# Deeper row buffering for the gathers of the routed-expert phase

A Trainium2 kernel in raw Bass, reviewed for correctness before it was run.

## The reference

~~~python
import numpy as np
import jax
import jax.numpy as jnp
def _softmax(x, axis=-1):
    return jax.nn.softmax(x, axis=axis)
def _gelu(x):
    return jax.nn.gelu(x, approximate=True)
def _silu(x):
    return jax.nn.silu(x)
def _sigmoid(x):
    return jax.nn.sigmoid(x)
def _layernorm(x, axis=-1, eps=1e-05):
    m = jnp.mean(x, axis=axis, keepdims=True)
    v = jnp.var(x, axis=axis, keepdims=True)
    return (x - m) / jnp.sqrt(v + eps)
def _scatter_add(tgt, idx, src, axis=0):
    return tgt.at[idx].add(src)
def _segment_sum(src, seg, n):
    return jax.ops.segment_sum(src, seg, n)
kernel_name = 'mk_decoder_preln_d1_seqx_r4_457c2c'
def setup_inputs(seed: int=0):
    np.random.seed(seed)
    _w = jnp.asarray
    def _rec_inputs():
        import jax
        import jax.numpy as jnp
        _rk = jax.random.key(seed)
        x = -0.000125 + 0.9999 * jax.random.normal(jax.random.fold_in(_rk, 1), (4, 512, 512), jnp.float32)
        _lenS = 512 - jax.random.randint(jax.random.fold_in(_rk, 7), (4,), 0, max(1, 512 // 4) + 1, jnp.int32)
        _lenS2 = 512 - jax.random.randint(jax.random.fold_in(_rk, 8), (4,), 0, max(1, 512 // 4) + 1, jnp.int32)
        itok_BxS_13_99985 = jax.random.randint(jax.random.fold_in(_rk, 11), (4, 512), 13, 99986, jnp.int32)
        _ctx_2048P = jax.random.normal(jax.random.fold_in(_rk, 12), (4, 16, 512), jnp.float32)
        _ctx_2048c = jax.random.dirichlet(jax.random.fold_in(_rk, 512), 0.3 * jnp.ones((16,), jnp.float32), (4, 512))
        _ctx_2048t = jnp.einsum('bsk,bkd->bsd', _ctx_2048c, _ctx_2048P)
        _ctx_2048t = _ctx_2048t * jax.lax.rsqrt(jnp.mean(jnp.square(_ctx_2048t)) + 1e-12) * 0.953939
        ctx_2048 = 6.82029e-06 + 0.0200006 * (_ctx_2048t + 0.3 * jax.random.normal(jax.random.fold_in(_rk, 612), (4, 512, 512), jnp.float32))
        return (x, itok_BxS_13_99985, ctx_2048)
    x, itok_BxS_13_99985, ctx_2048 = _rec_inputs()
    def _L0_attn_setup():
        import jax, jax.numpy as jnp
        import numpy as np
        B, N, DIM = (2, 512, 512)
        H, DH = (16, 128)
        SOFTCAP = 50.0
        SCALE = DH ** (-0.5)
        key = jax.random.key(seed)
        k1, k2, k3, k4 = jax.random.split(key, 4)
        s = 1.0 / np.sqrt(DIM)
        x = jax.random.normal(k1, (B, N, DIM), dtype=jnp.float32)
        w_qkv = jax.random.normal(k2, (DIM, 3 * H * DH), dtype=jnp.float32) * s
        w_gates = jax.random.normal(k3, (DIM, H), dtype=jnp.float32) * s
        w_out = jax.random.normal(k4, (H * DH, DIM), dtype=jnp.float32) * s
        return {'x': x, 'w_qkv': w_qkv, 'w_gates': w_gates, 'w_out': w_out}
    _L0_attn_all = _L0_attn_setup()
    _L0_attn_in = {k: v for k, v in _L0_attn_all.items() if k in ('w_qkv', 'w_gates', 'w_out')}
    del _L0_attn_all
    def _L0_xattn_setup():
        import jax, jax.numpy as jnp
        import numpy as np
        B, S, D = (4, 1024, 512)
        E = 4
        F = 2048 // E
        VOCAB = 25000
        key = jax.random.key(seed)
        k1, k2, k3, k4, k5 = jax.random.split(key, 5)
        hidden_states = jax.random.normal(k1, (B, S, D), dtype=jnp.float32)
        token_ids = jax.random.randint(k2, (B, S), 0, VOCAB, dtype=jnp.int64)
        Wg = jax.random.normal(k3, (E, F, D), dtype=jnp.float32) * 0.02
        Wu = jax.random.normal(k4, (E, F, D), dtype=jnp.float32) * 0.02
        Wd = jax.random.normal(k5, (E, D, F), dtype=jnp.float32) * 0.02
        return {'hidden_states': hidden_states, 'token_ids': token_ids, 'Wg': Wg, 'Wu': Wu, 'Wd': Wd}
    _L0_xattn_all = _L0_xattn_setup()
    _L0_xattn_in = {k: v for k, v in _L0_xattn_all.items() if k in ()}
    del _L0_xattn_all
    def _L0_ffn_setup():
        import jax, jax.numpy as jnp
        import numpy as np
        H = 512
        I = 352
        E = 8
        TOP_K = 2
        N_SHARED = 2
        I_SH = I * N_SHARED
        NORM_TOPK = True
        def _moe_forward(hidden_states, gate_w, expert_gate, expert_up, expert_down, shared_gate, shared_up, shared_down):
            bsz, seq_len, hdim = hidden_states.shape
            x = hidden_states.reshape(-1, hdim)
            logits = x @ gate_w.T
            probs = jax.nn.softmax(logits, axis=-1)
            routing_weights, selected = jax.lax.top_k(probs, TOP_K)
            if NORM_TOPK:
                routing_weights = routing_weights / (routing_weights.sum(axis=-1, keepdims=True) + 1e-20)
            combine = jnp.sum(jax.nn.one_hot(selected, E, dtype=routing_weights.dtype) * routing_weights[..., None], axis=1)
            g_sh = x @ shared_gate.T
            u_sh = x @ shared_up.T
            out = jax.nn.silu(g_sh) * u_sh @ shared_down.T
            g = jnp.einsum('nh,eih->nei', x, expert_gate)
            u = jnp.einsum('nh,eih->nei', x, expert_up)
            y = jnp.einsum('nei,ehi->neh', jax.nn.silu(g) * u, expert_down)
            out = out + jnp.einsum('neh,ne->nh', y, combine)
            return out.reshape(bsz, seq_len, hdim)
        key = jax.random.key(seed)
        ks = jax.random.split(key, 8)
        s = 0.02
        return {'hidden_states': jax.random.normal(ks[0], (1, 256, H), dtype=jnp.float32), 'gate_w': jax.random.normal(ks[1], (E, H), dtype=jnp.float32) * s, 'expert_gate': jax.random.normal(ks[2], (E, I, H), dtype=jnp.float32) * s, 'expert_up': jax.random.normal(ks[3], (E, I, H), dtype=jnp.float32) * s, 'expert_down': jax.random.normal(ks[4], (E, H, I), dtype=jnp.float32) * s, 'shared_gate': jax.random.normal(ks[5], (I_SH, H), dtype=jnp.float32) * s, 'shared_up': jax.random.normal(ks[6], (I_SH, H), dtype=jnp.float32) * s, 'shared_down': jax.random.normal(ks[7], (H, I_SH), dtype=jnp.float32) * s}
    _L0_ffn_all = _L0_ffn_setup()
    _L0_ffn_in = {k: v for k, v in _L0_ffn_all.items() if k in ('gate_w', 'expert_gate', 'expert_up', 'expert_down', 'shared_gate', 'shared_up', 'shared_down')}
    del _L0_ffn_all
    return {'x': x, 'itok_BxS_13_99985': itok_BxS_13_99985, 'ctx_2048': ctx_2048, 'L0_attn_w_qkv': _L0_attn_in['w_qkv'], 'L0_attn_w_gates': _L0_attn_in['w_gates'], 'L0_attn_w_out': _L0_attn_in['w_out'], 'L0_ffn_gate_w': _L0_ffn_in['gate_w'], 'L0_ffn_expert_gate': _L0_ffn_in['expert_gate'], 'L0_ffn_expert_up': _L0_ffn_in['expert_up'], 'L0_ffn_expert_down': _L0_ffn_in['expert_down'], 'L0_ffn_shared_gate': _L0_ffn_in['shared_gate'], 'L0_ffn_shared_up': _L0_ffn_in['shared_up'], 'L0_ffn_shared_down': _L0_ffn_in['shared_down']}
def reference(x, itok_BxS_13_99985, ctx_2048, L0_attn_w_qkv, L0_attn_w_gates, L0_attn_w_out, L0_ffn_gate_w, L0_ffn_expert_gate, L0_ffn_expert_up, L0_ffn_expert_down, L0_ffn_shared_gate, L0_ffn_shared_up, L0_ffn_shared_down):
    import jax
    import jax.numpy as jnp
    def _L0_attn_ref(x, w_qkv, w_gates, w_out):
        import jax, jax.numpy as jnp
        import numpy as np
        B, N, DIM = (2, 512, 512)
        H, DH = (16, 128)
        SOFTCAP = 50.0
        SCALE = DH ** (-0.5)
        b, n, _ = x.shape
        qkv = (x @ w_qkv).reshape(b, n, 3, H, DH).transpose(2, 0, 3, 1, 4)
        q, k, v = (qkv[0], qkv[1], qkv[2])
        q = q * SCALE
        sim = jnp.einsum('bhid,bhjd->bhij', q, k)
        sim = jnp.tanh(sim / SOFTCAP) * SOFTCAP
        mask_value = -jnp.finfo(sim.dtype).max
        causal_mask = jnp.triu(jnp.ones((n, n), dtype=bool), 1)
        sim = jnp.where(causal_mask, mask_value, sim)
        attn = jax.nn.softmax(sim, axis=-1)
        out = jnp.einsum('bhij,bhjd->bhid', attn, v)
        gates = jax.nn.sigmoid(x @ w_gates)
        out = out * gates.transpose(0, 2, 1)[..., None]
        out = out.transpose(0, 2, 1, 3).reshape(b, n, H * DH) @ w_out
        return out
    def _L0_xattn_ref(hidden_states, token_ids, Wg, Wu, Wd):
        import jax, jax.numpy as jnp
        import numpy as np
        B, S, D = (4, 1024, 512)
        E = 4
        F = 2048 // E
        VOCAB = 25000
        tokens_per_expert = VOCAB // E
        tid = jnp.clip(token_ids, 0, VOCAB - 1)
        expert_ids = jnp.minimum(tid // tokens_per_expert, E - 1)
        out = jnp.zeros_like(hidden_states)
        for e in range(E):
            g = jax.nn.silu(jnp.einsum('bsd,fd->bsf', hidden_states, Wg[e]))
            u = jnp.einsum('bsd,fd->bsf', hidden_states, Wu[e])
            y = jnp.einsum('bsf,df->bsd', g * u, Wd[e])
            out = jnp.where((expert_ids == e)[..., None], y, out)
        return out
    def _L0_ffn_ref(hidden_states, gate_w, expert_gate, expert_up, expert_down, shared_gate, shared_up, shared_down):
        import jax, jax.numpy as jnp
        import numpy as np
        H = 512
        I = 352
        E = 8
        TOP_K = 2
        N_SHARED = 2
        I_SH = I * N_SHARED
        NORM_TOPK = True
        def _moe_forward(hidden_states, gate_w, expert_gate, expert_up, expert_down, shared_gate, shared_up, shared_down):
            bsz, seq_len, hdim = hidden_states.shape
            x = hidden_states.reshape(-1, hdim)
            logits = x @ gate_w.T
            probs = jax.nn.softmax(logits, axis=-1)
            routing_weights, selected = jax.lax.top_k(probs, TOP_K)
            if NORM_TOPK:
                routing_weights = routing_weights / (routing_weights.sum(axis=-1, keepdims=True) + 1e-20)
            combine = jnp.sum(jax.nn.one_hot(selected, E, dtype=routing_weights.dtype) * routing_weights[..., None], axis=1)
            g_sh = x @ shared_gate.T
            u_sh = x @ shared_up.T
            out = jax.nn.silu(g_sh) * u_sh @ shared_down.T
            g = jnp.einsum('nh,eih->nei', x, expert_gate)
            u = jnp.einsum('nh,eih->nei', x, expert_up)
            y = jnp.einsum('nei,ehi->neh', jax.nn.silu(g) * u, expert_down)
            out = out + jnp.einsum('neh,ne->nh', y, combine)
            return out.reshape(bsz, seq_len, hdim)
        return _moe_forward(hidden_states, gate_w, expert_gate, expert_up, expert_down, shared_gate, shared_up, shared_down)
    x = x + _L0_attn_ref(_layernorm(x, axis=-1), L0_attn_w_qkv, L0_attn_w_gates, L0_attn_w_out)
    x = x + _L0_xattn_ref(_layernorm(x, axis=-1), itok_BxS_13_99985, ctx_2048, ctx_2048, ctx_2048)
    x = x + _L0_ffn_ref(_layernorm(x, axis=-1), L0_ffn_gate_w, L0_ffn_expert_gate, L0_ffn_expert_up, L0_ffn_expert_down, L0_ffn_shared_gate, L0_ffn_shared_up, L0_ffn_shared_down)
    return x
_drawn_inputs = setup_inputs
def setup_inputs(seed=0):
    import zlib
    import numpy as np
    out = dict(_drawn_inputs(seed))
    spreads = {}
    factors = {}
    for name, (base, spread) in spreads.items():
        noise = np.random.default_rng([zlib.crc32(name.encode()), seed]).standard_normal(out[name].shape)
        drawn = base * np.exp(spread * noise) if base else spread * noise
        out[name] = jnp.asarray(drawn.astype(out[name].dtype))
    for name, factor in factors.items():
        out[name] = (out[name] * factor).astype(out[name].dtype)
    return out
~~~

## The kernel before

This version passed the check below.

Parts that the change does not touch are left out, as marked.

~~~python
from contextlib import ExitStack
import concourse.bass as bass
from concourse import mybir
F32 = mybir.dt.float32
F32R = mybir.dt.float32r
ALU = mybir.AluOpType
ACT = mybir.ActivationFunctionType
P = 128
BATCH, SEQ, D = 4, 512, 512
T = BATCH * SEQ
KC = D // P
TILES = T // P
TB = SEQ // P
HEADS, DH = 16, 128
SOFTCAP = 50.0
SCALE = DH ** -0.5
EPS = 1e-5
PCOLS = sum(SEQ - P * j for j in range(TB))
BLOCK = 32
POFF = {0: 0, 1: SEQ, 3: 2 * SEQ - P, 2: 2 * SEQ}
VOCAB, TOKEN_EXPERTS = 25000, 4
IDS_PER_EXPERT = VOCAB // TOKEN_EXPERTS
PT = TILES // 2
XTILES = TILES + TOKEN_EXPERTS - 1
XBEFORE = (TILES - TB) - (TOKEN_EXPERTS - 1)
XEARLY = TILES - TB + TOKEN_EXPERTS
CLASSES = 3 * TOKEN_EXPERTS
FULL_STEPS = 3
EARLY_FROM, LATE_FROM = 6, 12
LATE = 3
EXPERTS, TOPK, INNER = 8, 2, 352
SHARED = 2 * INNER
ETILES = TOPK * T // P + EXPERTS - 1
ETABLE = ETILES + ETILES % 2
IC = -(-INNER // P)
SC = -(-SHARED // P)
GROUPS = HEADS // TB
U = HEADS * BATCH
CT_COLS = TOKEN_EXPERTS * KC * D
SH_COLS, SH_REST = D, SHARED - D
SH_WIDTH = 2 * D + -(-(2 * SH_REST + EXPERTS) // 64) * 64
SH_UP_COLS, SH_DOWN_COLS = KC * SH_WIDTH, SC * D
UP, DOWN = KC * 2 * INNER, IC * D
EXP_AT = CT_COLS + SH_UP_COLS + SH_DOWN_COLS
PRE_JOBS, PRE_JOB = 34, 1536
PRE_COLS = PRE_JOBS * PRE_JOB
assert PRE_COLS >= EXP_AT + EXPERTS * (UP + DOWN)
def build(nc, x, token_ids, wqk_in, wv_in, wgates, wo_in, pre, out):
    with ExitStack() as ctx:
        I32, U32 = mybir.dt.int32, mybir.dt.uint32
        SBUF0, ALIGN = 16512, 64
        OPERANDS, OPERAND_ALIGN = 192, 256
# ... lines 53 to 64 left out
        def sem(name):
            return ctx.enter_context(nc.semaphore(name))
        bank = [ctx.enter_context(nc.psum_tensor(f"bank{i}", [P, 512], F32)) for i in range(8)]
# ... lines 68 to 83 left out
        rows_at = sb.at
        rows = sb("rows", [P, TB, D])
        xT_odd = Region(rows_at)("xT_odd", [P, 2, KC, P], F32R)
        first_region = sb.at
        store = sb("store", [P, TOKEN_EXPERTS, 2, KC, D], F32R)
        ct_hi, ct_lo = store[:, :, 0], store[:, :, 1]
        xnT = [(store[:, at, 0], store[:, at, 1]) for at in (0, 2)]
        wv = store[:, 3]
        wv_hi, wv_lo = wv[:, 0], wv[:, 1]
        sb = Region(first_region)
        x3_late = sb("x3_late", [P, PT, D])
        routing_at = sb.at
        weights_at = first_region + 4 * TILES * D
        sb = Region(weights_at)
        expert_w = sb("expert_w", [P, 2, 2 * (UP + DOWN)], F32R)
        second_region = weights_at + 4 * 2 * (UP + DOWN)
        sb = Region(second_region)
        sh_up_hi = sb("sh_up_hi", [P, KC, SH_WIDTH], F32R)
        sh_up_lo = sb("sh_up_lo", [P, KC, SH_WIDTH], F32R)
        sh_down_hi = sb("sh_down_hi", [P, SC, D], F32R)
        sh_down_lo = sb("sh_down_lo", [P, SC, D], F32R)
        raw_at = sb.at
        x3_early = sb("x3_early", [P, PT, D])
        xT_hi = sb("xT_hi", [P, KC, P], F32R)
        xT_lo = sb("xT_lo", [P, KC, P], F32R)
        act_sb = sb("act_sb", [P, SHARED])
        aT_hi = sb("aT_hi", [P, SC, P], F32R)
        aT_lo = sb("aT_lo", [P, SC, P], F32R)
        assert sb.at <= nc.sbuf_usable_end
        early_acts = Region(raw_at)("early_acts", [P, LATE_FROM - 1 - EARLY_FROM, SHARED])
        mid_acts = Region(weights_at)("mid_acts", [P, EARLY_FROM - FULL_STEPS, SHARED])
        sb = Region(second_region + 4 * 2 * (UP + DOWN))
        aT_hi_late = sb("aT_hi_late", [P, SC, P], F32R)
        aT_lo_late = sb("aT_lo_late", [P, SC, P], F32R)
        assert sb.at <= second_region + 4 * 2 * KC * SH_WIDTH
        sb = Region(first_region)
        late_acts = sb("late_acts", [P, LATE, SHARED])
        aT_hi_odd = sb("aT_hi_odd", [P, SC, P], F32R)
        aT_lo_odd = sb("aT_lo_odd", [P, SC, P], F32R)
        assert sb.at <= routing_at
        sb = Region(second_region)
        place_hot = sb("place_hot", [P, TOPK * TILES, P], F32R)
        tile_hot = sb("tile_hot", [P, TOPK * TILES, ETABLE])
        tile_vals = sb("tile_vals", [P, TOPK * TILES, 3 * ETABLE], F32R)
        NE = EXPERTS * TILES
        class Routing:
            def __init__(self, name, at):
                self.region = sb = Region(at)
                self.chosen, self.running, self.ahead, self.places, self.above, self.restart = (
                    sb(f"{name}_{n}", [P, NE]) for n in ("chosen", "running", "ahead", "places", "above", "restart"))
                self.tile_of = sb(f"{name}_tile_of", [P, ETILES, EXPERTS - 1])
                self.tile_f = sb(f"{name}_tile_f", [P, ETILES])
                self.slot_f = sb(f"{name}_slot_f", [P, TILES])
                self.full, self.upto, self.base = (sb(f"{name}_{n}", [P, EXPERTS]) for n in ("full", "upto", "base"))
        by_router = Routing("by_router", routing_at)
        sb = by_router.region
        logits = sb("logits", [P, NE])
        choice = [sb(f"choice{c}", [P, NE]) for c in range(TOPK)]
        best = sb("best", [P, TILES, 8])
        best_at = sb("best_at", [P, TILES, 8], U32)
        best_f = sb("best_f", [P, TILES, TOPK])
        odd_f = sb("odd_f", [P, ETILES])
        share = sb("share", [P, TOPK, TILES])
        share_hi = sb("share_hi", [P, TOPK, TILES], F32R)
        share_lo = sb("share_lo", [P, TOPK, TILES])
        slot_e = sb("slot_e", [P, TOPK, TILES], U32)
        slot_bits = sb("slot_bits", [P, 2, TOPK * TILES], U32)
        slot_at = sb("slot_at", [P, 2, TOPK * TILES])
        ids_f = sb("ids_f", [P, 2, ETILES])
        weights_e = sb("weights_e", [P, ETILES])
        row_max = sb("row_max", [P, TILES])
        row_sum = sb("row_sum", [P, TILES])
        ids_e = sb("ids_e", [P, ETILES], U32)
        expert_e = sb("expert_e", [P, ETILES], I32)
        loads_e = sb("loads_e", [P, ETILES], I32)
        place_e = sb("place_e", [P, ETILES], I32)
        expert_end = sb("expert_end", [P, EXPERTS], I32)
        assert sb.at <= weights_at
        def x3(t):
            return x3_early[:, t, :] if t < PT else x3_late[:, t - PT, :]
        sb = Region(second_region)
        xn = rows
        causal = sb("causal", [P, 2, P])
        gate_den = sb("gate_den", [P, TILES, HEADS])
# ... lines 168 to 177 left out
        ids_ge = by_id.region("ids_ge", [P, TOKEN_EXPERTS + 1, TILES])
        class_len, class_end, class_base = (by_id.region(f"class_{n}", [P, CLASSES]) for n in ("len", "end", "base"))
        whole, past_first, past_second, step_first, step_second = (
            by_id.region(n, [P, TOKEN_EXPERTS]) for n in ("whole", "past_first", "past_second", "step_first", "step_second"))
# ... lines 182 to 203 left out
        wqk_parts = nc.dram_tensor("wqk_parts", (HEADS, 2, P, 2 * KC * DH), F32, kind="Internal").ap()
        wo_parts = nc.dram_tensor("wo_parts", (HEADS, P, 2 * D), F32, kind="Internal").ap()
        wv_parts = nc.dram_tensor("wv_parts", (GROUPS, P, 2 * KC * D), F32, kind="Internal").ap()
        pre_parts = nc.dram_tensor("pre_parts", (P, 2, PRE_COLS), F32, kind="Internal").ap()
        xn_rows = nc.dram_tensor("xn_rows", (T, D), F32, kind="Internal").ap()
        xs = nc.dram_tensor("xs", (XTILES * P, D), F32, kind="Internal").ap()
        xs_out = nc.dram_tensor("xs_out", (XTILES * P, D), F32, kind="Internal").ap()
        x3_rows = nc.dram_tensor("x3_rows", (T + P, D), F32, kind="Internal").ap()
# ... lines 212 to 224 left out
        """ + " ".join(f"{ph}_{n}" for ph in "xse" for n in ("xT_ready", "xT_hi", "xT_lo", "up", "silu", "act", "aT_ready", "aT_hi", "aT_lo", "y", "y_out"))
        names += " " + " ".join(f"{n}{j}" for n in ("x_row", "e_row", "x_y_stored") for j in range(2))
        S = {n: sem(n) for n in names.split()}
        scat = [S[f"scat{i}"] for i in range(TB)]
        gath = [S[f"gath{i}"] for i in range(PT)]
        XT, AT, YB, X_LAST = 4, 5, 7, 6
        XT_DVE = (6, 3)
        NSUMS = SEQ // BLOCK * (P // BLOCK) * TB
        sums = bank[6][:, 0:NSUMS].rearrange("p (c a j) -> p c a j", a=P // BLOCK, j=TB)
        totals = bank[6][0:BLOCK, NSUMS:NSUMS + SEQ // BLOCK]
        FIRST_ROUTED = 12
        ZTILES = 4
        NCH = {"x": KC, "s": SC, "e": IC}
        SH_BANKS = ((0, SH_COLS), (SH_COLS, SH_COLS), (2 * SH_COLS, 2 * SH_REST + EXPERTS))
        ACT_PARTS = ((0, SH_COLS), (SH_COLS, SHARED))
        HALVES = {"x": 1, "s": 2, "e": 1}
        WIDTH = {"x": D, "s": INNER, "e": INNER}
        NSTEPS = {"x": XTILES, "s": TILES, "e": ETILES}
# ... lines 243 to 251 left out
                step(i, 1)
            if stop % 2:
                step(stop // 2, 0)
        def by_fours(engine, step, start, stop):
            first, end = -(-start // 4), stop // 4
            for g in range(start, 4 * first):
                step(g // 4, g % 4)
            with engine.Fori(first, end) as i:
                for j in range(4):
                    step(i, j)
            for g in range(4 * end, stop):
                step(g // 4, g % 4)
        TURNED_FROM = 4
        TAIL_BANKS = ((0, 1, 2, 3), (1, 2, 3, 1))
        X_FIRST, LAST_AT = 7, 3
        def third_bank(u):
            return 7 if u + 2 <= U - TB else 0
        FIRST_BANKS = (2, 3, 4, 6)
        FIRST_GROUPS = ((0, 2), (2, 3), (3, 4))
        FIRST_V = (0, 1, 5, 7)
        WARM = 24
        LN_LAST = 2 * BATCH + len(FIRST_GROUPS) - 1
        WG_LO = 32
        LN_X, LN_IN = 2, 5
        XN_TURN = LN_IN + 5
        def v_tile(u):
            return u + TB - 1 if 1 <= u <= U - TB else None
        def v_before(u):
            return min(TB + max(u - 1, 0), U)
        SH_PIECES = 2 * (2 * KC + 4)
        E_ROWS, E_AHEAD = 4, 6
        FIRST_DVE = 6
        def by_dve(g):
            return g >= FIRST_DVE and g % 4 != 1
        def xT_bank(ph, g):
            of = XT_DVE[g % 2] if ph == "e" and by_dve(g) else XT
            return bank[of][:, :].rearrange("p (k n) -> p k n", k=KC)
        LAST_PARTS = ((0, SEQ), (SEQ, SEQ), (2 * SEQ, 2 * P))
        PRE_SLOTS = [u for u in range(HEADS + 2, U) if u % TB != 1][:PRE_JOBS]
        CT_JOBS = -(-CT_COLS // PRE_JOB)
        def pre_job(u):
            return PRE_SLOTS.index(u) if u in PRE_SLOTS else None
        def xnT_slot(u):
            b, h = divmod(u, HEADS)
            t = h - XN_TURN
            return TB * (b + 1) + t if b + 1 < BATCH and 0 <= t < TB else None
        def gates_slot(u):
            b, h = divmod(u, HEADS)
            return b + 1 if b + 1 < BATCH and h == XN_TURN + TB else None
        block = ctx.enter_context(nc.Block())
        xv = x.rearrange("(t p) d -> p t d", p=P)
        ov = out[0:T].rearrange("(t p) d -> p t d", p=P)
        def triple(out_ap, a_hi, a_lo, b_hi, b_lo, first, last):
            nc.tensor.matmul(out_ap, a_hi, b_hi, start=first, stop=False)
            nc.tensor.matmul(out_ap, a_hi, b_lo, start=False, stop=False)
            return nc.tensor.matmul(out_ap, a_lo, b_hi, start=False, stop=last)
        QUADS = P // BLOCK
        def every(row, k):
            return row.rearrange("p (m k) -> p k m", k=KC)[:, k, :]
        def load_turned(tile, source, done):
            for r in range(QUADS):
                nc.sync.dma_start(tile[r * BLOCK:(r + 1) * BLOCK, :].rearrange("x (a q) -> x a q", a=QUADS),
                                  source[:, r * P:(r + 1) * P].rearrange("(a x) q -> x a q", x=BLOCK)).then_inc(done, 16)
        def plain(split):
            return split.bitcast(F32)
        def act_of(t):
# ... lines 318 to 323 left out
            if t == LATE_FROM - 1:
                return rows[:, 2:4, :].rearrange("p a d -> p (a d)")[:, 0:SHARED]
            return late_acts[:, t - LATE_FROM, :]
        PLACES = [*range(LATE_FROM), TILES - 1, *range(LATE_FROM, TILES - 1)]
        LATE_AT = TILES - LATE
        LATE_BANKS = (3, 0, 1)
# ... lines 330 to 340 left out
        LN_GROUPS = ((0,), (1, 2, 3)) + tuple(tuple(range(TB * b, TB * b + TB)) for b in range(1, BATCH))
        HALF = P // 2
# ... lines 343 to 346 left out
        LAST_PARTS_X = ((0, KC // 2), (KC // 2, KC))
# ... lines 348 to 354 left out
        def _(sp):
# ... lines 356 to 405 left out
            for u in range(U):
# ... lines 407 to 449 left out
                if u + 1 < HEADS:
                    sp.wait_ge(S["wqk_split"], 2 * u + 4)
                    store_wqk(u + 1)
                    if u + 2 < HEADS:
                        sp.dma_start(wqk_raw[:, :, :, :], wqk_in[u + 2]).then_inc(S["wqk_loaded"], 16)
                if 2 <= u < 2 + len(fills):
                    rows_of, done, at = fills[u - 2]
                    fill(rows_of, done, at, min(ZTILES, rows_of.shape[0] // P - at))
# ... lines 458 to 467 left out
                if u == U - TB + 1:
                    sp.wait_ge(S["pv_ready"], U - TB)
                    load_ct(1)
            sp.wait_ge(S["zero_filled_x"], 16 * len(fills))
            def load_row(ph, source, g, j):
                load_turned(rows[:, j, :], source[bass.ds(g * P, P)], S[f"{ph}_row{j}"])
            def load_plain(ph, source, g, j):
                sp.dma_start(rows[:, j, :], source[g * P:(g + 1) * P]).then_inc(S[f"{ph}_row{j}"], 16)
            def store_y(ph, target, g, j):
                sp.wait_ge(S[f"{ph}_y_out"], g + 1)
                sp.dma_start(target[bass.ds(g * P, P)], rows[:, 2 + j, :]).then_inc(S[f"{ph}_y_stored{j}"], 16)
            def step(ph, source, target, i, j, first=False, load=True):
                g = 2 * i + j
# ... lines 481 to 503 left out
            def store_x3(t):
                sp.wait_ge(S["x3_ready"], t + 1)
                sp.dma_start(x3_rows[t * P:(t + 1) * P], x3(t)).then_inc(S[f"x3_stored{t % 2}"], 16)
            def turn_x3(t):
                sp.wait_ge(S[f"x3_stored{t % 2}"], 16 * (t // 2) + 16)
                load_turned(x3(t), x3_rows[t * P:(t + 1) * P], S[f"x3_turned{t % 2}"])
            def load_expert(e):
# ... lines 511 to 513 left out
                if e >= 2:
                    tiles_before = sp.value_load(expert_end[0:1, e - 2:e - 1], min_val=1, max_val=ETILES)
                for part, used, lo, n in (("up", "e_up", 0, UP), ("down", "e_aT_ready", UP, DOWN)):
                    if e:
# ... lines 518 to 549 left out
            for e in range(2, EXPERTS):
                load_expert(e)
            sp.wait_ge(S["e_added"], 16 * ETILES)
            for n in range(LATE):
                sp.dma_start(resid[:, LATE_FROM + n, :], ov[:, LATE_FROM + n, :]).then_inc(S[f"late_loaded{n}"], 16)
# ... lines 555 to 557 left out
            sp.wait_ge(S["late_stored"], 16 * LATE)
        @block.gpsimd
        def _(pool):
            nc.gpsimd.memset(ident[:, :], 0.0).then_inc(S["const_ready"], 1)
            nc.gpsimd.memset(neghalf[:, :], -0.5).then_inc(S["const_ready"], 1)
            pool.wait_ge(S["const_ready"], 2)
            nc.gpsimd.affine_select(out=ident[:, :], in_=ident[:, :], compare_op=ALU.not_equal, fill=1.0, base=0,
                                    pattern=[[-1, P]], channel_multiplier=1).then_inc(S["const_ready"], 1)
            def rsqrt(n, lo=0, hi=TB):
                pool.wait_ge(S["ln_eps"], n + 1)
                nc.gpsimd.tensor_tensor(rstd[:, lo:hi], vareps[:, lo:hi], neghalf[:, lo:hi], ALU.pow).then_inc(S["ln_rstd"], 1)
            def low(raw, hi, lo, hi_done, n, done):
                pool.wait_ge(S[hi_done], n)
                nc.gpsimd.tensor_tensor(lo, raw, hi.bitcast(F32), ALU.subtract).then_inc(S[done], 1)
            def low_qk(v, c):
                low(wqk_raw[:, c, :, :], wqk_hi[:, c, :, :], wqk_lo[:, c, :, :], "wqk_hi_done", 2 * v + c + 1, "wqk_split")
# ... lines 574 to 589 left out
            low_qk(0, 1)
            nc.gpsimd.memset(causal[:, :, :], 1.0).then_inc(S["const_ready"], 1)
            nc.gpsimd.memset(earlier[:, :], 1.0).then_inc(S["const_ready"], 1)
            nc.gpsimd.memset(ones[:, :], 1.0).then_inc(S["const_ready"], 1)
            nc.gpsimd.iota(iota[:, :], [[1, P]], base=0, channel_multiplier=0, allow_small_or_imprecise_dtypes=True).then_inc(S["const_ready"], 1)
            nc.gpsimd.memset(zeros[:, :], 0.0).then_inc(S["zeros_ready"], 1)
            nc.gpsimd.iota(token[:, :, :], [[0, TOPK], [P, TILES]], base=1, channel_multiplier=1, allow_small_or_imprecise_dtypes=True).then_inc(S["zeros_ready"], 1)
            nc.gpsimd.iota(spare[:, :], [[1, 1]], base=T + 1, channel_multiplier=1, allow_small_or_imprecise_dtypes=True).then_inc(S["zeros_ready"], 1)
            pool.wait_ge(S["const_ready"], 7)
            nc.gpsimd.affine_select(out=causal[:, :, :], in_=causal[:, :, :], compare_op=ALU.is_ge, fill=0.0, base=0,
                                    pattern=[[0, 2], [1, P]], channel_multiplier=-1).then_inc(S["const_ready"], 1)
            nc.gpsimd.affine_select(out=earlier[:, :], in_=earlier[:, :], compare_op=ALU.is_gt, fill=0.0, base=0,
                                    pattern=[[1, P]], channel_multiplier=-1).then_inc(S["const_ready"], 1)
            pool.wait_ge(S["const_ready"], 9)
            def mask(u):
                pool.wait_ge(S["exp_done"], u + 1)
                for diagonal in (probs[:, 0:2 * SEQ].rearrange("p (a c) -> p a c", a=2)[:, :, 0:P],
                                 probs[:, POFF[3]:POFF[3] + 2 * P].rearrange("p (a c) -> p a c", a=2)):
                    nc.gpsimd.tensor_tensor(diagonal, diagonal, causal[:, :, :], ALU.mult).then_inc(S["masked"], 1)
            def scatter_x(b, i):
                pool.wait_ge(S["xr_ready"], TB * b + i + 1)
                nc.gpsimd.indirect_dma_start(xs, bass.IndirectOffsetOnAxis(slot_x[:, TB * b + i:TB * b + i + 1], 0), xrows[:, i, :], None).then_inc(scat[i], 16)
            ln = len(FIRST_GROUPS)
            for u in range(U):
                b, h = divmod(u, HEADS)
# ... lines 615 to 638 left out
            pool.wait_ge(S["exp_done"], last + 1)
            nc.gpsimd.tensor_tensor(probs[:, 0:P], probs[:, 0:P], causal[:, 0, :], ALU.mult).then_inc(S["masked"], 1)
            rsqrt(ln)
            for i in range(TB):
# ... lines 643 to 650 left out
            for n, (to, part, first) in enumerate(pieces):
# ... lines 652 to 654 left out
                for at in (0, half):
                    nc.gpsimd.dma_start(flat[:, at:at + half], pre_parts[:, part, first + at:first + at + half]).then_inc(S["sh_loaded"], 16)
            def gather_x(t):
                if t >= 2:
                    pool.wait_ge(gath[(t - 2) % PT], 16 * ((t - 2) // PT) + 16)
                tiles = XEARLY if t < PT else XTILES
                nc.gpsimd.indirect_dma_start(x3(t), None, xs_out[0:tiles * P, :], bass.IndirectOffsetOnAxis(slot_x[:, t:t + 1], 0)).then_inc(gath[t % PT], 16)
            pool.wait_ge(S["sh_loaded"], 16 * SH_PIECES)
            nc.gpsimd.memset(plain(sh_down_lo[0:HALF, SC - 1, :]), 0.0).then_inc(S["sh_zeroed"], 1)
            for j in range(2):
                pool.wait_ge(S[f"x_y_stored{j}"], 16 * len(range(j, XEARLY, 2)))
            for t in range(TB):
                gather_x(t)
            rsqrt(LN_LAST)
            for t in range(TB, PT - 1):
                gather_x(t)
            rsqrt(LN_LAST + 1)
            gather_x(PT - 1)
            for j in range(2):
                pool.wait_ge(S[f"x_y_stored{j}"], 16 * len(range(j, XTILES, 2)))
            gather_x(PT)
            rsqrt(LN_LAST + 2)
            for t in range(PT + 1, TILES):
                gather_x(t)
            for k in range(3, len(LN_GROUPS)):
                rsqrt(LN_LAST + k)
            def gather(g):
                if g < 2:
                    pool.wait_ge(S["s_xT_ready"], TILES - 1 + g)
                else:
                    pool.wait_ge(S[f"e_row{g % 2}"], 16 * (g // 2))
                if g >= E_ROWS:
                    pool.wait_ge(S["e_xT_ready"], g - E_ROWS + 1)
                nc.gpsimd.indirect_dma_start(rows[:, g % E_ROWS, :], None, x3_rows, bass.IndirectOffsetOnAxis(ids_e[:, g:g + 1], 0)).then_inc(S[f"e_row{g % 2}"], 16)
            def add_rows(g):
                pool.wait_ge(S["e_y_out"], g + 1)
                if g:
                    pool.wait_ge(S["e_added"], 16 * g)
                nc.gpsimd.indirect_dma_start(out, bass.IndirectOffsetOnAxis(ids_e[:, g:g + 1], 0), x3_early[:, g % E_ROWS, :], None, compute_op=ALU.add).then_inc(S["e_added"], 16)
            pool.wait_ge(S["spare_filled"], 32)
            for j in range(2):
                pool.wait_ge(S[f"x3_stored{j}"], 16 * (TILES // 2))
            pool.wait_ge(S["ids_ready"], 1)
            for g in range(E_AHEAD):
                gather(g)
            pool.wait_ge(S["stored"], 16 * (LATE_AT + 1))
            for g in range(ETILES):
                if g + E_AHEAD < ETILES:
                    gather(g + E_AHEAD)
                add_rows(g)
        @block.scalar
        def _(act):
            def high_v(g, k):
                if g == 0:
                    act.wait_ge(S[f"wv_first{k}"], 16)
                else:
                    act.wait_ge(S["wv_loaded"], 16 * g)
                    act.wait_ge(S["vt_ready"], TB * g)
                    act.wait_ge(S["wv_stored"], 16 * g)
                nc.scalar.activation(wv_hi[:, k, :], wv_raw[:, k, :], ACT.Copy).then_inc(S["wv_hi_done"], 1)
            def high_qk(v, c):
                act.wait_ge(S["wqk_loaded"], 16 * v + 16)
                if v:
                    act.wait_ge(S["k_ready" if c else "q_ready"], v)
                    act.wait_ge(S["wqk_stored"], 16 * v)
                nc.scalar.activation(wqk_hi[:, c, :, :], wqk_raw[:, c, :, :], ACT.Copy).then_inc(S["wqk_hi_done"], 1)
            def high_wo(w):
                act.wait_ge(S["wo_loaded"], 16 * w + 16)
                if w >= 2:
                    act.wait_ge(S["y_ready"], TB * (w - 1))
                    act.wait_ge(S["wo_stored"], 16 * w)
                nc.scalar.activation(wo_hi[:, w % 2, :], wo_raw[:, :], ACT.Copy).then_inc(S["wo_hi_done"], 1)
            def high_pre(j):
                act.wait_ge(S["pre_loaded"], 16 * j + 16)
                if j:
                    act.wait_ge(S["pre_stored"], 16 * j)
                nc.scalar.activation(pre_split[:, 0, :], pre_raw[:, :], ACT.Copy).then_inc(S["pre_hi"], 1)
            def xnT_high(t, of):
                b, i = divmod(t, TB)
# ... lines 734 to 829 left out
            def y_copy(ph, i, j, wait=True, of=YB):
                act.wait_ge(S[f"{ph}_y"], 2 * i + j + 1)
                if wait:
                    act.wait_ge(S[f"{ph}_y_stored{j}"], 16 * i)
                nc.scalar.activation(rows[:, 2 + j, :], bank[of][:, :], ACT.Copy).then_inc(S[f"{ph}_y_out"], 1)
            def y_copy_e(g):
                act.wait_ge(S["e_y"], g + 1)
                if g >= E_ROWS:
                    act.wait_ge(S["e_added"], 16 * (g - E_ROWS + 1))
                nc.scalar.activation(x3_early[:, g % E_ROWS, :], bank[YB][:, :], ACT.Copy).then_inc(S["e_y_out"], 1)
            def aT_high_last():
                act.wait_ge(S["x_aT_ready"], XTILES)
# ... lines 842 to 850 left out
            def step(ph, i, j, first=False, last=False, wait=True):
                g = 2 * i + j
                W = WIDTH[ph]
# ... lines 854 to 865 left out
            def step_e(g):
# ... lines 867 to 869 left out
                nc.scalar.activation(act_sb[:, 0:INNER], bank[0][:, 0:INNER], ACT.Silu).then_inc(S["e_silu"], 1)
                if g < ETILES - 1:
                    xT_high("e", g + 1)
                else:
# ... lines 874 to 899 left out
            def silu_s(g, half):
                act.wait_ge(S["s_up"], 2 * g + half + 1)
                if half == 0:
# ... lines 903 to 908 left out
                    if g == LATE_FROM - 1:
                        for j in range(2):
                            act.wait_ge(S[f"x_y_stored{j}"], 16 * len(range(j, XTILES, 2)))
                    if g == LATE_FROM:
                        act.wait_ge(S["s_xT_ready"], TILES - 3)
# ... lines 914 to 949 left out
        def _(dve):
# ... lines 951 to 1119 left out
            def sum_keys(u):
                if u == 0:
                    dve.wait_ge(S["sums_zeroed"], 1)
                for j in range(TB):
                    cols = probs[:, POFF[j]:POFF[j] + SEQ - P * j].rearrange("p (c k) -> p c k", k=BLOCK)
                    last = nc.vector.tensor_reduce(sums[:, j * P // BLOCK:, 0, j], cols, mybir.AxisListType.X, ALU.add, apply_transpose=True)
                last.then_inc(S["keys_summed"], 1)
            def y_factors(u):
                b, h = divmod(u, HEADS)
                dve.wait_ge(S["keys_summed"], u + 1)
                for a in range(1, P // BLOCK):
                    last = nc.vector.tensor_copy(sums[0:BLOCK, :, a, :], sums[a * BLOCK:a * BLOCK + BLOCK, :, 0, :])
                link(last)
                link(nc.vector.tensor_reduce(totals, sums[0:BLOCK, :, :, :].rearrange("p c a j -> p c (a j)"), mybir.AxisListType.X, ALU.add))
                for a in range(P // BLOCK):
                    rows_of = slice(a * BLOCK, a * BLOCK + BLOCK)
                    last = nc.vector.tensor_tensor(denom[rows_of, :], totals.rearrange("p (t a) -> p t a", a=P // BLOCK)[:, :, a], gate_den[rows_of, TB * b:TB * b + TB, h], ALU.mult)
                link(last)
                nc.vector.reciprocal(factor[:, u % 2, :], denom[:, :]).then_inc(S["factor_done"], 1)
# ... lines 1139 to 1178 left out
            for n in range(2, TB):
                v_low(n, FIRST_V[n])
            ln = len(FIRST_GROUPS)
            for u in range(U):
                b, h = divmod(u, HEADS)
# ... lines 1184 to 1249 left out
                    ln_apply(ln, TB * (BATCH - 1) + i, xrows[:, i, :], "xr_ready")
            def weights_ready(part, g):
                loads = dve.value_load(loads_e[0:1, g:g + 1], min_val=16, max_val=16 * EXPERTS)
                dve.wait_ge(S[part], loads)
            def xT_low(ph, g):
                if ph == "e":
                    weights_ready("up_loaded", g)
                dve.wait_ge(S[f"{ph}_xT_hi"], g + 1)
                nc.vector.tensor_tensor(xT_lo[:, :, :], xT_bank(ph, g), xT_hi[:, :, :].bitcast(F32), ALU.subtract).then_inc(S[f"{ph}_xT_lo"], 1)
            def turn_rows_x(i, j):
                dve.wait_ge(S["x_xT_lo"], 2 * i + j)
                dve.wait_ge(S[f"x_row{j}"], 16 * QUADS * i + (16 if j else 32 - 16 * QUADS))
                turn(rows[:, j, :]).then_inc(S["x_xT_ready"], 1)
            def turn_x3(t):
                dve.wait_ge(S["s_xT_lo"], t)
                dve.wait_ge(S[f"x3_turned{t % 2}"], 16 * QUADS * (t // 2 - TURNED_FROM // 2) + 16 * QUADS)
                turn(x3(t)).then_inc(S["s_xT_ready"], 1)
            def shared_add(n):
                if n >= LATE_AT:
                    dve.wait_ge(S[f"late_loaded{n - LATE_AT}"], 16)
                dve.wait_ge(S["s_y"], n + 1)
                row = resid[:, PLACES[n], :]
                nc.vector.tensor_tensor(row, bank[y_bank(n)][:, :], row, ALU.add).then_inc(S["s_y_out"], 1)
            def turn_row_parts_e(t, lo, hi):
                if lo == 0:
                    dve.wait_ge(S[f"e_row{t % 2}"], 16 * (t // 2) + 16)
                    dve.wait_ge(S["e_xT_lo"], t - 1)
                to = xT_bank("e", t)
                for n in range(lo, hi):
                    i, q = n // QUADS, n % QUADS
                    part = rows[i * BLOCK:(i + 1) * BLOCK, t % E_ROWS, :].rearrange("p (k n) -> p k n", k=KC)[:, :, q * BLOCK:(q + 1) * BLOCK]
                    last = nc.vector.transpose(to[q * BLOCK:(q + 1) * BLOCK, :, i * BLOCK:(i + 1) * BLOCK], part)
                if hi == QUADS * QUADS:
                    last.then_inc(S["e_xT_ready"], 1)
            def step(ph, g, j=0, first=False, last=False, between=None):
                W, H = WIDTH[ph], HALVES[ph]
                for i in range(H):
                    dve.wait_ge(S[f"{ph}_silu"], H * g + i + 1)
                    part = act_sb[:, i * W:i * W + W]
                    if ph == "e":
                        nc.vector.scalar_tensor_tensor(out=part, in0=bank[1][:, 0:W], scalar=weights_e[:, g:g + 1], in1=part, op0=ALU.mult, op1=ALU.mult).then_inc(S["e_act"], 1)
                    else:
                        nc.vector.tensor_tensor(part, part, bank[X_FIRST if first else 0][:, 0:W], ALU.mult).then_inc(S["x_act"], 1)
                if not last:
                    xT_low(ph, g + 1)
                if ph == "e" and first:
                    shared_add(LATE_AT - 1)
                if between:
                    between()
                if ph == "e":
                    weights_ready("down_loaded", g)
                last_x = last and ph == "x"
                parts = LAST_PARTS_X if last_x else aT_parts(ph)
                for n, (c0, c1) in enumerate(parts):
                    w = chunk(ph, c0)[1]
                    of = last_bank(c0, c1) if last_x else aT_bank(ph, c0, c1, w)
                    read = n + 1 if last_x else sum(p[0] // KC <= c0 // KC for p in parts)
                    dve.wait_ge(S[f"{ph}_aT_hi"], len(aT_parts(ph)) * g + read)
                    nc.vector.tensor_tensor(aT_lo[0:w, c0:c1, :], of, aT_hi[0:w, c0:c1, :].bitcast(F32), ALU.subtract).then_inc(S[f"{ph}_aT_lo"], 1)
            def add_x(t):
                dve.wait_ge(gath[t % PT], 16 * (t // PT) + 16)
# ... lines 1311 to 1430 left out
            def read_table():
                dve.wait_ge(S["table_ready"], 1)
                table = bank[2]
                link(nc.vector.tensor_scalar(ids_f[:, 0, :], table[:, 0:ETILES], 0.5, spare[:, 0:1], ALU.is_lt, ALU.mult))
                link(nc.vector.scalar_tensor_tensor(out=ids_f[:, 1, :], in0=table[:, 0:ETILES], scalar=-1.0, in1=ids_f[:, 0, :], op0=ALU.add, op1=ALU.add))
                nc.vector.tensor_copy(ids_e[:, :], ids_f[:, 1, :]).then_inc(S["ids_ready"], 1)
                link(nc.vector.tensor_copy(weights_e[:, :], table[:, ETABLE:ETABLE + ETILES]))
                link(nc.vector.tensor_tensor(weights_e[:, :], table[:, 2 * ETABLE:2 * ETABLE + ETILES], weights_e[:, :], ALU.add))
            def tables():
                w = by_router
                route_tiles(w, ETILES, expert_e)
                link(nc.vector.tensor_copy(expert_end[:, :], w.upto[:, :]))
                link(nc.vector.tensor_scalar(loads_e[:, :], w.tile_f[:, :], 16.0, 16.0, ALU.mult, ALU.add))
# ... lines 1444 to 1532 left out
        def _(pe):
# ... lines 1534 to 1722 left out
            def down(ph, g, hi, lo, second, between=None, to=YB, parts=None):
# ... lines 1724 to 1726 left out
                for c in range(NCH[ph]):
# ... lines 1728 to 1730 left out
                    for n, (c0, _) in enumerate(parts):
                        if c == c0:
                            pe.wait_ge(S[f"{ph}_aT_lo"], len(aT_parts(ph)) * g + n + 1)
                    last = triple(bank[to][:, :], aT_hi[0:w, c, :], aT_lo[0:w, c, :], hi(c, w), lo(c, w), c == 0, c == NCH[ph] - 1)
                last.then_inc(S[f"{ph}_y"], 1)
# ... lines 1736 to 1842 left out
            def transpose_rows_e(i, j):
                pe.wait_ge(S[f"e_row{j % 2}"], 32 * i + 16 * (j // 2) + 16)
                for k in range(KC):
                    last = nc.tensor.transpose(bank[XT][:, k * P:k * P + P], rows[:, j % 4, k * P:k * P + P], ident[:, :])
                last.then_inc(S["e_xT_ready"], 1)
            def e_step(i, j, first=False, second=True, early=False):
                g = 4 * i + j
# ... lines 1850 to 1905 left out
def kernel(x, itok_BxS_13_99985, ctx_2048, L0_attn_w_qkv, L0_attn_w_gates, L0_attn_w_out, L0_ffn_gate_w, L0_ffn_expert_gate, L0_ffn_expert_up, L0_ffn_expert_down, L0_ffn_shared_gate, L0_ffn_shared_up, L0_ffn_shared_down):
# ... lines 1907 to 1935 left out
    args = [nc.dram_tensor(n, a.shape, mybir.dt.from_np(a.dtype), kind="ExternalInput").ap() for n, a in arrays.items()]
    args.append(nc.dram_tensor("out", (T + P, D), F32, kind="ExternalOutput").ap())
# ... lines 1938 to 1941 left out
~~~

## The change

The change lets the gathers of the routed-expert phase run further ahead of the transposes that consume them. Tiles whose index modulo four is 0, 2 or 3 alternate between their old slot in `rows` and a new slot in `more_rows`, placed in shared up-projection weights that are dead by then. Residue 1 keeps a single slot and the old lead of six tiles, while the other residues are issued eight tiles ahead. `row_depth`, `gathered_after` and `rows_e` hold the slot rule for the Pool gathers and the Vector transposes.

~~~diff
--- before.py
+++ after.py
@@ -114,8 +114,10 @@
         mid_acts = Region(weights_at)("mid_acts", [P, EARLY_FROM - FULL_STEPS, SHARED])
         sb = Region(second_region + 4 * 2 * (UP + DOWN))
         aT_hi_late = sb("aT_hi_late", [P, SC, P], F32R)
         aT_lo_late = sb("aT_lo_late", [P, SC, P], F32R)
+        DEEP = (0, 2, 3)
+        more_rows = sb("more_rows", [P, len(DEEP), D])
         assert sb.at <= second_region + 4 * 2 * KC * SH_WIDTH
         sb = Region(first_region)
         late_acts = sb("late_acts", [P, LATE, SHARED])
         aT_hi_odd = sb("aT_hi_odd", [P, SC, P], F32R)
@@ -278,9 +280,16 @@
             return u + TB - 1 if 1 <= u <= U - TB else None
         def v_before(u):
             return min(TB + max(u - 1, 0), U)
         SH_PIECES = 2 * (2 * KC + 4)
-        E_ROWS, E_AHEAD = 4, 6
+        E_ROWS = 4
+        def row_depth(g):
+            return 2 * E_ROWS if g % E_ROWS in DEEP else E_ROWS
+        def gathered_after(g):
+            return g - (8 if g % E_ROWS in DEEP else 6)
+        def rows_e(g):
+            at = g % E_ROWS
+            return rows[:, at, :] if g % row_depth(g) < E_ROWS else more_rows[:, DEEP.index(at), :]
         FIRST_DVE = 6
         def by_dve(g):
             return g >= FIRST_DVE and g % 4 != 1
         def xT_bank(ph, g):
@@ -682,11 +691,11 @@
                 if g < 2:
                     pool.wait_ge(S["s_xT_ready"], TILES - 1 + g)
                 else:
                     pool.wait_ge(S[f"e_row{g % 2}"], 16 * (g // 2))
-                if g >= E_ROWS:
-                    pool.wait_ge(S["e_xT_ready"], g - E_ROWS + 1)
-                nc.gpsimd.indirect_dma_start(rows[:, g % E_ROWS, :], None, x3_rows, bass.IndirectOffsetOnAxis(ids_e[:, g:g + 1], 0)).then_inc(S[f"e_row{g % 2}"], 16)
+                if g >= row_depth(g):
+                    pool.wait_ge(S["e_xT_ready"], g - row_depth(g) + 1)
+                nc.gpsimd.indirect_dma_start(rows_e(g), None, x3_rows, bass.IndirectOffsetOnAxis(ids_e[:, g:g + 1], 0)).then_inc(S[f"e_row{g % 2}"], 16)
             def add_rows(g):
                 pool.wait_ge(S["e_y_out"], g + 1)
                 if g:
                     pool.wait_ge(S["e_added"], 16 * g)
@@ -694,14 +703,16 @@
             pool.wait_ge(S["spare_filled"], 32)
             for j in range(2):
                 pool.wait_ge(S[f"x3_stored{j}"], 16 * (TILES // 2))
             pool.wait_ge(S["ids_ready"], 1)
-            for g in range(E_AHEAD):
-                gather(g)
+            for g in range(ETILES):
+                if gathered_after(g) < 0:
+                    gather(g)
             pool.wait_ge(S["stored"], 16 * (LATE_AT + 1))
             for g in range(ETILES):
-                if g + E_AHEAD < ETILES:
-                    gather(g + E_AHEAD)
+                for t in range(g, ETILES):
+                    if gathered_after(t) == g:
+                        gather(t)
                 add_rows(g)
         @block.scalar
         def _(act):
             def high_v(g, k):
@@ -1276,9 +1287,9 @@
                     dve.wait_ge(S["e_xT_lo"], t - 1)
                 to = xT_bank("e", t)
                 for n in range(lo, hi):
                     i, q = n // QUADS, n % QUADS
-                    part = rows[i * BLOCK:(i + 1) * BLOCK, t % E_ROWS, :].rearrange("p (k n) -> p k n", k=KC)[:, :, q * BLOCK:(q + 1) * BLOCK]
+                    part = rows_e(t)[i * BLOCK:(i + 1) * BLOCK, :].rearrange("p (k n) -> p k n", k=KC)[:, :, q * BLOCK:(q + 1) * BLOCK]
                     last = nc.vector.transpose(to[q * BLOCK:(q + 1) * BLOCK, :, i * BLOCK:(i + 1) * BLOCK], part)
                 if hi == QUADS * QUADS:
                     last.then_inc(S["e_xT_ready"], 1)
             def step(ph, g, j=0, first=False, last=False, between=None):
~~~

## The check

The check is the build for the chip, then a run in the instruction-level simulator with its race detector on. The run must end, and the outputs must be finite and agree with the reference within bounds. The ways it can end:

A. it passes
B. a data race: two accesses to the same memory (SBUF, PSUM or DRAM) that nothing orders, a PSUM bank conflict among them
C. a semaphore race: a wait that different increments can meet, or an increment or clear that is not ordered with a wait and can change what the wait sees
D. deadlock or hang: instructions wait on each other for ever, whether the build finds the cycle, the simulator stops, or the run times out
E. NaN or inf turns up in an output or on the way
F. wrong values: finite, but they differ from the reference by more than the check allows
G. a read of memory that was never written or still holds another tile's data, or an access out of bounds
H. the build refuses the kernel: no space, an operand or instruction that the hardware rules do not allow, or a check of the builder such as low-precision accumulation
I. the chip stops the program with an error

## The review, before the run

**Space.** `more_rows` follows `aT_lo_late`. The region starts at second_region + 4·2·(2816+1536) = +34816. The two late aT tensors take 6144 bytes and `more_rows` takes 3·512·4 = 6144, so it ends at +47104. The limit 4·2·KC·SH_WIDTH is 8·4·1472 = 47104. The assert holds exactly, provided that alignment adds no padding. `tile_vals` ends at +36864, below `more_rows` at +40960, and `expert_w` ends at +34816.

**Old contents of that space.** `more_rows` lies over the tail of `sh_up_lo`. Its first writer is `gather(4)`, which no longer waits on `e_xT_ready`. It still follows `pool.wait_ge(S["ids_ready"], 1)`. The ids come from the table, which needs every tile's router logits, so the shared up products on PE precede it. Safe.

**Gather order and counts.** ETILES is 39. The opening loop issues 0 to 7. The main loop then issues 8 at g=0, 10 at g=2, 9 and 11 at g=3, 12 at g=4, 14 at g=6, 13 and 15 at g=7, and so on. Each parity stays ascending, so `16 * (g // 2)` on `e_row{g % 2}` still means that all earlier gathers of that parity have landed. Each tile from 8 to 38 is issued once.

**Deadlock.** `gather(9)` before `add_rows(3)` waits for `e_xT_ready` 6, as before. `gather(8)` needs only 1 and `gather(11)` only 4. No wait is stronger than before.

**Reuse as the Pool sees it.** `gather(g)` waits for `g - row_depth(g) + 1`, the transpose of the tile that last occupied the same slot. This protects tile g-8 for deep residues and tile g-4 for residue 1. It is right only if every reader uses `rows_e`.

**Readers.** The Vector reader was changed: `part = rows_e(t)[...]`. The PE reader was not: `transpose_rows_e` still reads `rows[:, j % 4, k * P:k * P + P]`. `by_dve(g)` is `g >= FIRST_DVE and g % 4 != 1` with FIRST_DVE = 6. The tiles left to PE are therefore 0 to 5, then 9, 13 and so on. Residue 1 always stays in `rows[:, 1]`, and tiles 0, 2 and 3 have `g % 8 < 4`, so they also match.

Tile 4 does not match. Its residue is 0, its depth is 8, and 4 % 8 = 4, so `rows_e(4)` is `more_rows[:, 0, :]`. PE still reads `rows[:, 0]`, which holds tile 0. The place that deserves least trust is this pair, the unchanged PE transpose against the new slot rule.

**What orders that PE read against the next writer.** The next write to `rows[:, 0]` is `gather(8)`. It waits for `e_row0` >= 64 (tiles 0, 2, 4 and 6 landed), `e_xT_ready` >= 1 (tile 0 transposed) and `stored`, which concerns the shared output. PE's tile 4 transpose waits for `e_row0` >= 48 and raises `e_xT_ready` to 5. The Pool does not wait for 5, and PE does not wait for tile 8's count of 80.

Neither access orders the other. Before the change, `gather(8)` waited for `e_xT_ready` >= 5, which closed exactly this pair. Now the write probably lands around expert step 1, while PE reads tile 4 around step 3. PE would take tile 0's or tile 8's rows, or a mixture. Values would be wrong as well, but the race detector should object before any comparison.

The calls in the PE section are not visible. The conclusion rests on `by_dve` and `xT_bank`, which place tile 4 in the PE bank XT.

**Other points.** `e_row` thresholds on the Vector and PE sides are unchanged. dtypes match (F32 rows into F32 slots). Every slot is gathered in full before its intended reader. Numerics of all other tiles are untouched.

Chances: A 7%, B 78%, C 3%, D 2%, E 1%, F 6%, G 1%, H 2%, I 0%.

Forecast: B

## The result

The version failed with a data race.

~~~text
RaceCondition: Single-core race (core 0)
READ(rows_64) without proper synchronization with prior op WRITE(rows_64) that updates e_row0 to 80, but this READ only waited on e_row0 >= 48. The prior op is SDMA packets on SWDGE queue 0 (qPoolDynamic) engines 0,1,2,3,4,5,6,7,8,9,10,11,12,13,14,15 (#64 on engine 0).
Prior Instruction I-1980 :  PL DMACopy out=[dt.float32@rows_64_set:[[2048, 128], [1, 512]]] in=[dt.float32@x3_rows_set:[[512, 2176], [1, 512]], dt.uint32@ids_e_119_set+8:[[39, 128], [1, 1]], R[Pool_last_index_1978]] queue=qPoolDynamic mode=Copy oob_is_err=True cce_op=AluOpType.bypass single_packet=False ant_dge_precooked=False  update:S[e_row0]+=16
Current Instruction I-20914 :  PE Matmult wait:S[e_row0]>=48 out=[dt.float32@bank4_set:[[512, 128], [1, 128]]] in=[dt.float32@ident_50_set:[[128, 128], [1, 128]], dt.float32@rows_64_set:[[2048, 128], [1, 128]]] start_tensor_calc=True stop_tensor_calc=True is_transpose=True tile_size=(128, 128) tile_position=(0, 0) 
~~~

## The repair

A later version passed the same check. Against the failing version:

~~~diff
--- before.py
+++ after.py
@@ -1847,20 +1847,21 @@
             def e_up(g, p, first=False, between=None):
                 products = [[lambda k, at=part + c * INNER: expert_w[:, bass.ds(p, 1), at + 2 * INNER * k:at + 2 * INNER * k + INNER].rearrange("p a n -> p (a n)")
                              for part in (0, UP)] for c in range(2)]
                 up("e", g, products, first, between)
             def e_down(g, p, second, between=None):
                 down("e", g, *[lambda c, w, at=part: expert_w[0:w, bass.ds(p, 1), at + c * D:at + c * D + D].rearrange("p a n -> p (a n)")
                                for part in (2 * UP, 2 * UP + DOWN)], second, between)
             def transpose_rows_e(i, j):
                 pe.wait_ge(S[f"e_row{j % 2}"], 32 * i + 16 * (j // 2) + 16)
+                row = rows_e(E_ROWS * i + j) if isinstance(i, int) else rows[:, j % E_ROWS, :]
                 for k in range(KC):
-                    last = nc.tensor.transpose(bank[XT][:, k * P:k * P + P], rows[:, j % 4, k * P:k * P + P], ident[:, :])
+                    last = nc.tensor.transpose(bank[XT][:, k * P:k * P + P], row[:, k * P:k * P + P], ident[:, :])
                 last.then_inc(S["e_xT_ready"], 1)
             def e_step(i, j, first=False, second=True, early=False):
                 g = 4 * i + j
                 following = []
                 if first:
                     following.append(place(g + 1))
                 else:
                     p = place(g - 1)
                     if early or not by_dve(2 * E_ROWS + j + 1):
~~~

## Why

The change moves some gathered tiles to a new buffer, but one of the two readers of that buffer keeps the old address. `rows_e` puts a tile in `more_rows` when its residue modulo four is in `DEEP` and `g % row_depth(g)` is not below `E_ROWS`. For tile 4 the residue is 0, the depth is 8 and 4 % 8 = 4, so `gather(4)` fills `more_rows[:, 0, :]`. The Vector reader follows the rule with `part = rows_e(t)[...]`. The PE reader, `transpose_rows_e`, still reads `rows[:, j % 4, k * P:k * P + P]`.

The numbers in the message name both tiles. For an even tile number 4·i + j, the PE threshold `32 * i + 16 * (j // 2) + 16` equals 8·(4·i + j) + 16. The value 48 therefore means tile 4, however the call splits it into i and j. The access starts at offset 0 of `rows_64`, which is slot 0.

On the other side, `e_row0` rises by 16 for tiles 0, 2, 4, 6 and 8 in that order, so the increment to 80 belongs to `gather(8)`. The index operand `ids_e_119_set+8` agrees. `rows_e(8)` is `rows[:, 0, :]`, since 8 % 8 = 0.

Nothing orders these two. `gather(8)` now waits for `e_xT_ready` at 8 − 8 + 1 = 1, which is the transpose of tile 0. Before the change it waited for 8 − 4 + 1 = 5, which is the transpose of tile 4. Pool also waits for `e_row0` at 64 and for `stored`, and neither says anything about that PE read. PE waits only for 48, and tile 8 brings the count to 80. In the simulated run the write was the prior operation, and the detector rejected the read.

The race is the visible half of the fault. PE is also reading the wrong buffer: slot 0 of `rows` holds tile 0, tile 8 or part of each, and never tile 4. The run stopped before any comparison, so the wrong values are not run.

In the repair, `row = rows_e(E_ROWS * i + j) if isinstance(i, int) else rows[:, j % E_ROWS, :]`, together with the transpose that now reads `row`, sends the PE read of tile 4 to `more_rows[:, 0, :]`. That cures both halves. The threshold 48 covers the landing of `gather(4)`. The next writer of that slot is `gather(12)`, which waits for `e_xT_ready` at 5, the increment of tile 4's transpose. Slot 0 of `rows` is then read for tile 0 only before `gather(8)`, whose wait for 1 is correct.

The other branch serves an i that is not a Python integer and keeps the old address. It is right for residue 1, whose depth stays 4. The context line `if early or not by_dve(2 * E_ROWS + j + 1)` fits this, because without `early` it admits only j + 1 = 1. Writing `j % E_ROWS` for `j % 4` changes nothing.

Restoring only the wait for 5 in `gather(8)` would order this pair but leave PE reading tile 0's rows in place of tile 4's. That is not run.

The evidence does not show the call that transposes tile 4, nor the size of the error the output would have had. The passing repair implies that this call has an integer i, since otherwise the address would not have changed.

## On a chip

Yes, it would do harm on a chip: PE would transpose the rows of tile 0 or tile 8, or a mixture, as if they were tile 4, and no error is to be expected from it. This rests on the addresses in the code and on the Trainium skill, page "Trainium Architecture — The Big Picture", which says that engines run independently and that unsynchronized access to the same memory is a real hazard; no chip run is shown.

## The review in hindsight

The review named the fault and the letter. The deciding step was to ask which readers use the new rule ("It is right only if every reader uses `rows_e`") and then to test each tile left to PE by number. That singled out tile 4 with `4 % 8 = 4`, and the wait of `gather(8)`, lowered from 5 to 1, gave the race. The thresholds 48 and 80 in the review are those of the tool message.

One estimate was not confirmed: "the write probably lands around expert step 1". Pool issues `gather(8)` in trip g=0, before `add_rows(0)`, so it does not wait for `e_y_out` of step 0. The wait on `stored` ahead of that loop may still hold it until the first expert step on Vector, where `shared_add(LATE_AT - 1)` runs. The stores that raise `stored` are not printed, and the message gives no times. The forecast did not depend on it.

## What to carry to other kernels

When a buffer gains slots, list every reader and writer on every engine and evaluate the slot rule for each tile number that each one handles, the first unrolled tiles included. Where a helper replaces the index on one engine, every other access to the same buffer must use it too or be shown to give the same slot for the tiles it handles. A reuse wait lowered to match a greater depth protects only readers that use the new address. Adding back an ordering can silence a race while the read still goes to the wrong slot, so check the address before the semaphore.
